# A change to a kernel

A Trainium2 kernel in raw Bass. Each change is traced through the code before it is run; then its result is given, and at the end why.

## The inputs

The reference program's inputs, by name, type and shape:

~~~text
x: float32 [4, 256, 256]
ctx_2048: float32 [4, 256, 256]
L0_attn_ln_g: float32 [256]
L0_attn_ln_b: float32 [256]
L0_attn_Wq: float32 [256, 256]
L0_attn_bq: float32 [256]
L0_attn_Wk: float32 [256, 256]
L0_attn_bk: float32 [256]
L0_attn_Wv: float32 [256, 256]
L0_attn_bv: float32 [256]
L0_attn_Wo: float32 [256, 256]
L0_attn_bo: float32 [256]
L0_ffn_router_w: float32 [32, 256]
L0_ffn_w_gate: float32 [32, 256, 96]
L0_ffn_w_up: float32 [32, 256, 96]
L0_ffn_w_down: float32 [32, 96, 256]
~~~

## The kernel

This version passes the check below. Parts that the changes do not touch are left out, as marked.

~~~python
from contextlib import ExitStack
import concourse.bass as bass
from concourse import mybir
F32 = mybir.dt.float32
F32R = mybir.dt.float32r
BF16 = mybir.dt.bfloat16
F16 = mybir.dt.float16
U32 = mybir.dt.uint32
ALU = mybir.AluOpType
ACT = mybir.ActivationFunctionType
AX = mybir.AxisListType
P = 128
NB, S, D = 4, 256, 256
T = NB * S
NT = T // P
KT = D // P
HALF = T // 2
NH, DH = 16, 16
NPAIR = NH // 2
ROWS = 64
MAXROW = 3 * DH
VW = DH + 1
EPS = 1e-5
FP8_MAX, ACT_FLOOR, W_FLOOR = 448.0, 1e-4, 1e-6
NE, TOPK, NI = 32, 8, 96
GE = 4
GROUPS = NE // GE
GW = GE * NI
CH = GW // P
PERIOD = 2
NEG = -1e30
C_ID, C_QH, C_QL, C_KH, C_KL, C_MS, C_MT, C_ONE = range(8)
LAG = 11
STEPS = 54
AT = {"N": 0, "A": 0, "W": 1, "Q": 4, "X": 5, "Y": 8, "R": 9}
def host_constants():
# ... lines 37 to 54 left out
    c[:, C_ONE * P + 2:] = np.arange(P)[:, None] // 32 == np.arange(4)
    return c
def decoder_layer(nc, consts, x, ctx_2048, ln_g, ln_b, Wq, bq, Wk, bk, Wv, bv, Wo, bo,
                  router_w, w_gate, w_up, w_down, out):
    routing_dram = nc.dram_tensor("routing_t", [NE, T], F32).ap()
# ... lines 60 to 62 left out
    def sb(name, shape, dt, over=None):
        size = {BF16: 2, F16: 2}.get(dt, 4)
        for s in shape[1:]:
            size *= s
        at = (cursor[0] + 31) // 32 * 32 if over is None else over
        cursor[0] = at + size if over is None else cursor[0]
        address[name] = at
        return nc.alloc_sbuf_tensor_at(name, shape, dt, offset=at)
    cst = sb("cst", [P, C_ONE * P + 6], F32)
    R = sb("R", [P, 4, 4, P], F32R)
# ... lines 73 to 91 left out
    cq = sb("cq", [P, 2 * NB, D], BF16)
    cqt = sb("cqt", [P, NB, KT, D], BF16)
    wam = sb("wam", [P, 6, 16], F32)
    xam = sb("xam", [P, NB, 5, 4], F32)
# ... lines 96 to 139 left out
    sg = sb("sg", [P, 2, T], F32)
    tg = sb("tg", [P, 2, T], F32)
    hf = sb("hf", [P, 2, T], F32)
    hh = sb("hh", [P, 2, T], F32R)
    hl = sb("hl", [P, 2, T], F32R)
    yt = sb("yt", [P, KT, T], F32)
    wT_sb = sb("wT_sb", [NE, T], F32)
    ident = cst[:, C_ID * P:(C_ID + 1) * P]
    with ExitStack() as ctx:
        ps = ctx.enter_context(nc.psum_tensor("ps", [P, 8, 512], F32))
        def sem(name):
            return ctx.enter_context(nc.semaphore(name))
        SB = ps[:, 0:2, :]
        TB = ps[:, 2:4, :]
        OB = ps[:, 4:6, :]
        M0, M1 = 6, 7
        d_const, d_par, d_bias, d_ctx, d_rw = (sem(n) for n in ("d_const", "d_par", "d_bias", "d_ctx", "d_rw"))
        d_x = [sem(f"d_x{b}") for b in range(NB)]
        d_w = [sem(f"d_w{i}") for i in range(4)]
        d_max = [sem(f"d_max{b}") for b in range(NB)]
        d_wst = [sem(f"d_wst{i}") for i in range(2)]
        d_wb = [sem(f"d_wb{i}") for i in range(2)]
        d_rt, d_out = sem("d_rt"), sem("d_out")
        cvt = sem("cvt")
        names = ("ah al atp av_ready avt_n bias_x cab car cev cs1 cs2 cs3 cs4 csb csc csf ctp down e_ready ers "
                 "exs fin ftp gate ghi glo hhi hlo hmul lg lmxs mng mnl mtp pff ph16 phh pj pl16 pll prb qam qev "
                 "qs1 qs2 qs3 qs4 qsb qsc qsf qtp reps rev rev2 rin rp rtp rwt s_max s_ready silu t_ready tmul "
                 "tps up vsub v3 vev vpj whi wlo wo wrs wrts wss wte wtp wus x1 x2 xmm xscs yev yh yl ytp yzero "
                 "zff zh zl ztp").split()
        g = {n: sem("s_" + n) for n in names}
        ln_bn, ln_ag, ln_ri, ln_rs, ln_zn = ([sem(f"ln{i}_{n}") for i in range(3)]
                                             for n in ("bn", "ag", "ri", "rs", "zn"))
        block = ctx.enter_context(nc.Block())
        def bs(b):
            return slice(b * S, (b + 1) * S)
        def rows_of(step, name):
            b = step - (LAG + 9) - AT[name]
            return b // 8 if b >= 0 and b % 8 == 0 and b // 8 < NB else None
        def load_group(sp, n, buf):
            for k, w in enumerate((w_gate, w_up)):
                for kt in range(KT):
                    sp.dma_start(wstage[:, buf, k, kt * GW:(kt + 1) * GW].rearrange("p (e i) -> p e i", e=GE),
                                 w[bass.ds(n * GE, GE), kt * P:(kt + 1) * P, :].rearrange("e p i -> p e i")
                                 ).then_inc(d_wst[buf], 16)
            sp.dma_start(wstage[:, buf, 2, :].rearrange("p (c d) -> p c d", c=CH),
                         w_down.rearrange("e i d -> (e i) d")[bass.ds(n * GW, GW), :]
                         .rearrange("(c p) d -> p c d", p=P)).then_inc(d_wst[buf], 16)
        def load_routing(sp, n, buf):
            for c in range(CH):
                lo = c * P
                while lo < (c + 1) * P:
                    e = lo // NI
                    hi = min((e + 1) * NI, (c + 1) * P)
                    sp.dma_start(wb[lo - c * P:hi - c * P, buf, c, :],
                                 routing_dram[bass.ds(n * GE + e, 1), :].partition_broadcast(hi - lo)
                                 ).then_inc(d_wb[buf], 16)
                    lo = hi
        WB_DMAS = 6
        WST_DMAS = 5
        def heads(v):
            return v.rearrange("p (h d) -> p h d", h=NH)
        def value_part(act, t, i):
            o = t % 2
            if i == 0:
                act.wait_ge(g["vev"], t + 1)
            else:
                act.wait_ge(g["vsub"], 2 * t + i)
            src = vf[:, o] if i == 0 else vr[:, o, i - 1]
            act.activation(vs[:, t, :, i, 0:DH], heads(src), ACT.Copy).then_inc(g["v3"], 1)
        def value_rest(pool, t, i):
            o = t % 2
            pool.wait_ge(g["v3"], 3 * t + i + 1)
            src = vf[:, o] if i == 0 else vr[:, o, 0]
            pool.tensor_tensor(heads(vr[:, o, i]), heads(src), vs[:, t, :, i, 0:DH], ALU.subtract
                               ).then_inc(g["vsub"], 1)
        def rsqrt(pool, ln, b):
            pool.wait_ge(ln_ri[ln], b + 1)
            t = slice(2 * b, 2 * b + 2)
            pool.tensor_tensor(rstd[:, ln, t], rs_in[:, ln, t], cst_half.to_broadcast([P, 2]), ALU.pow
                               ).then_inc(ln_rs[ln], 1)
        def split_lo(pool, n, buf, part):
            pool.wait_ge(g["ghi"], 3 * n + part + 1)
            pool.tensor_tensor(gl[:, buf, part], wstage[:, buf, part], gh[:, buf, part].bitcast(F32), ALU.subtract
                               ).then_inc(g["glo"], 1)
        def pool_experts(pool):
            for part in range(3):
                split_lo(pool, 0, 0, part)
            def period(i, last):
                for pg in range(PERIOD):
                    n = i * PERIOD + pg
                    pool.wait_ge(d_wb[pg], (i + 1) * (16 * WB_DMAS))
                    for c in range(CH):
                        for h in range(2):
# ... lines 233 to 236 left out
                            pool.tensor_tensor(tg[:, j, hs], sg[:, j, hs], wb[:, pg, c, hs], ALU.mult
                                               ).then_inc(g["tmul"], 1)
                        if not (last and pg == PERIOD - 1):
                            split_lo(pool, n + 1, 1 - pg, c)
            with pool.Fori(0, GROUPS // PERIOD - 1) as i:
                period(i, False)
            period(GROUPS // PERIOD - 1, True)
        def bf16_bank(bank):
            return ps[:, bank, 0:256].bitcast(BF16)
        def project_bank(u):
            return u % 2 if u < 4 else 2 + u % 2
        def stack_bank(u, lp):
            return 2 + lp if u < 4 else 4 + lp % 2
        def stack_evac(eng, u, which_eng, which_pair=None):
            half, which, mt = u // 4, u % 4 // 2, u % 2
            dst = kst if which else qst
            for lp in range(which_eng, 4, 2):
                if which_pair not in (None, lp // 2):
                    continue
                k = 4 * u + lp
                eng.wait_ge(g["rp"], k + 1)
                o = dst[:, 4 * mt + lp, half * HALF:(half + 1) * HALF]
                i = ps[:, stack_bank(u, lp), :]
                one = cst[:, C_ONE * P:C_ONE * P + 1]
                if which_eng == 0:
                    if which:
                        ins = eng.activation(o, i, ACT.Identity, bias=one)
                    else:
                        ins = eng.activation(o, i, ACT.Copy)
                    ins.then_inc(g["rev"], 1)
                else:
                    if which:
                        ins = eng.tensor_scalar(o, i, one, None, ALU.add)
                    else:
                        ins = eng.tensor_copy(o, i)
                    ins.then_inc(g["rev2"], 1)
        def act_experts(act):
            def period(i):
                for pg in range(PERIOD):
                    for c in range(CH):
# ... lines 277 to 282 left out
                        for h in range(2):
                            hs = slice(h * HALF, (h + 1) * HALF)
                            act.wait_ge(g["hmul"], n * 2 + (h + 1))
                            act.activation(hh[:, j, hs], hf[:, j, hs], ACT.Copy).then_inc(g["hhi"], 1)
            with act.Fori(0, GROUPS // PERIOD) as i:
                period(i)
        def pe_experts(pe, f32_product):
            ks = range(KT)
            def hidden(n, buf, c, first=False):
                for h in range(2):
                    hs = slice(h * HALF, (h + 1) * HALF)
                    for part, done in ((0, "silu"), (1, "hmul")):
                        if not first:
                            pe.wait_ge(g[done], (n - 1) * 2 + (h + 1))
                        cs = [slice(k * GW + c * P, k * GW + (c + 1) * P) for k in ks]
                        f32_product(ps[:, 2 * part + h, :], [gh[:, buf, part, s] for s in cs],
                                    [gl[:, buf, part, s] for s in cs], [zth[:, k, hs] for k in ks],
                                    [ztl[:, k, hs] for k in ks], True, True
                                    ).then_inc(g["gate" if part == 0 else "up"], 1)
            def output(n, buf, c):
                j = (buf * CH + c) % 2
                for h in range(2):
                    hs = slice(h * HALF, (h + 1) * HALF)
                    pe.wait_ge(g["hhi"], n * 2 + (h + 1))
                    pe.wait_ge(g["hlo"], n * 2 + (h + 1))
                    for k in ks:
                        w = slice(c * D + k * P, c * D + (k + 1) * P)
                        mm = f32_product(ps[:, 4 + 2 * k + h, :], [gh[:, buf, 2, w]], [gl[:, buf, 2, w]],
                                         [hh[:, j, hs]], [hl[:, j, hs]], False, True)
                mm.then_inc(g["down"], 1)
            def weights(n, part):
                pe.wait_ge(g["ghi"], n * 3 + (part + 1))
                pe.wait_ge(g["glo"], n * 3 + (part + 1))
# ... lines 316 to 326 left out
            def period(i, last):
                for pg in range(PERIOD):
                    for c in range(CH):
                        grp = i * PERIOD + pg
                        n = grp * CH + c
                        if not (last and pg == PERIOD - 1 and c == CH - 1):
                            if c == CH - 1:
                                weights(grp + 1, 1)
                                hidden(n + 1, 1 - pg, 0)
                            else:
                                hidden(n + 1, pg, c + 1)
                        if c == 0:
# ... lines 339 to 343 left out
        def quant_scales(dve, am, floor, ready, s_safe, s_scale, n):
            src = am[:, 1, :] if ready == "car" else am[:, 0, :]
            dve.wait_ge(g[ready], n)
            dve.tensor_scalar(am[:, 2, :], src, floor, None, ALU.max).then_inc(g[s_safe], 1)
            dve.wait_ge(g[s_safe], 3 * n - 2)
            dve.tensor_scalar(am[:, 3, :], am[:, 2, :], 1.0 / FP8_MAX, None, ALU.mult).then_inc(g[s_safe], 1)
            dve.reciprocal(am[:, 0, :], am[:, 2, :]).then_inc(g[s_safe], 1)
            dve.wait_ge(g[s_safe], 3 * n)
            dve.tensor_scalar(am[:, 4, :], am[:, 0, :], FP8_MAX, None, ALU.mult).then_inc(g[s_scale], 1)
            dve.wait_ge(g[s_scale], n)
        def round_step(dve, src, dst, s_exp, s_magic, n):
            dve.tensor_scalar(dst.bitcast(U32), src.bitcast(U32), 0x7F800000, None, ALU.bitwise_and
                              ).then_inc(g[s_exp], 1)
            dve.wait_ge(g[s_exp], n)
            dve.tensor_scalar(dst, dst, 2.0 ** -6, 1.5 * 2.0 ** 20, ALU.max, ALU.mult).then_inc(g[s_magic], 1)
# ... lines 359 to 384 left out
        def split_hi(dve, n, buf, part, i):
            dve.wait_ge(d_wst[buf], (i + 1) * (16 * WST_DMAS))
            dve.tensor_copy(gh[:, buf, part], wstage[:, buf, part]).then_inc(g["ghi"], 1)
        def dve_experts(dve):
            for part in range(3):
                split_hi(dve, 0, 0, part, 0)
            def period(i, last):
                for pg in range(PERIOD):
                    for c in range(CH):
# ... lines 394 to 401 left out
                        for h in range(2):
                            hs = slice(h * HALF, (h + 1) * HALF)
                            dve.wait_ge(g["hhi"], n * 2 + (h + 1))
                            dve.tensor_tensor(hl[:, j, hs], hf[:, j, hs], hh[:, j, hs].bitcast(F32), ALU.subtract
                                              ).then_inc(g["hlo"], 1)
                        if not (last and pg == PERIOD - 1):
                            if c == 0:
                                dve.wait_ge(g["down"], (i * PERIOD + pg) * CH + 1)
                            split_hi(dve, 0, 1 - pg, c, i if pg == 0 else i + 1)
            with dve.Fori(0, GROUPS // PERIOD - 1) as i:
                period(i, False)
# ... lines 413 to 448 left out
            for b in range(NB):
                sp.wait_ge(g["fin"], b + 1)
                sp.dma_start(out[b].rearrange("(t p) d -> p t d", p=P), xs[:, 2 * b:2 * b + 2, :]).then_inc(d_out, 16)
            sp.wait_ge(d_out, 16 * NB)
        @block.gpsimd
        def _(pool):
            pool.memset(zeros_bf[:, :], 0.0).then_inc(g["yzero"], 1)
            pool.memset(vs[:, :, :, 0, DH:VW], 1.0).then_inc(g["yzero"], 1)
            pool.memset(vs[:, :, :, 1:3, DH:VW], 0.0).then_inc(g["yzero"], 1)
            pool.wait_ge(d_const, 16)
            rsqrt(pool, 0, 0)
            for b in range(NB):
                if b + 1 < NB:
                    rsqrt(pool, 0, b + 1)
                pool.wait_ge(g["zh"], b + 1)
                pool.tensor_tensor(ztl[:, :, bs(b)], zf[:, b % 2], zth[:, :, bs(b)].bitcast(F32), ALU.subtract
                                   ).then_inc(g["zl"], 1)
            pool.wait_ge(g["yzero"], 3)
            for i in (2, 3):
                pool.wait_ge(g["whi"], i + 1)
                pool.tensor_tensor(wl[:, i], wraw[:, i], wh[:, i].bitcast(F32), ALU.subtract).then_inc(g["wlo"], 1)
            pool.wait_ge(g["cab"], 1)
            pool.partition_all_reduce(wam[:, 1, :], wam[:, 0, :], P, bass.bass_isa.ReduceOp.max).then_inc(g["car"], 1)
            cw4 = cw[:, :, :].rearrange("p a (k c) -> p (a k) c", c=P)
            cm4 = cm[:, :, :].rearrange("p a (k c) -> p (a k) c", c=P)
            for t in range(2):
                for i in range(2):
                    value_rest(pool, t, i)
            pool.wait_ge(g["csc"], 1)
            pool.tensor_tensor(cw4, cw4, wam[:, 4, :].unsqueeze(2).to_broadcast([P, 16, P]), ALU.mult
                               ).then_inc(g["cs1"], 1)
            for t in range(2, 4):
                for i in range(2):
                    value_rest(pool, t, i)
            for step in range(STEPS):
                if step < 8 and step % 2 == 1:
                    for i in range(2):
                        value_rest(pool, 4 + step // 2, i)
                if step == 1:
                    pool.wait_ge(g["cs3"], 1)
                    pool.wait_ge(g["cs1"], 1)
                    pool.tensor_tensor(cw4, cw4, cm4, ALU.add).then_inc(g["cs4"], 1)
                if step == 3:
                    pool.wait_ge(g["cs4"], 1)
                    pool.tensor_tensor(cq[:, :, :].rearrange("p a (k c) -> p (a k) c", c=P), cw4, cm4, ALU.subtract
                                       ).then_inc(g["csb"], 1)
                if 8 <= step < 8 + NT:
                    if step == 8:
                        pool.wait_ge(d_bias, 32)
                        pool.wait_ge(ln_zn[0], NT)
                    pool.tensor_tensor(xs[:, step - 8], xs[:, step - 8], bob[:, :], ALU.add
                                       ).then_inc(g["bias_x"], 1)
                m = step - LAG
                if 0 <= m < NB * NPAIR:
                    pool.wait_ge(g["ph16"], m + 1)
                    pool.tensor_tensor(ptl[:, m % 2], pt[:, m % 2], pth[:, m % 2], ALU.subtract
                                       ).then_inc(g["pl16"], 1)
                for name, ln in (("W", 1), ("X", 2)):
                    b = rows_of(step, name)
                    if b is not None:
                        rsqrt(pool, ln, b)
            pool_experts(pool)
        @block.scalar
        def _(act):
            act.dma_start(cst[:, :], consts).then_inc(d_const, 16)
            for i, v in enumerate((ln_g, ln_b, bq, bk)):
                act.dma_start(prow[2 * i:2 * i + 2, :], v.rearrange("(t p) -> t p", p=P)).then_inc(d_par, 16)
            for dst, v in ((bvb, bv), (bob, bo)):
                act.dma_start(dst[:, :], v.rearrange("(a n) -> a n", a=1).partition_broadcast(P)).then_inc(d_bias, 16)
            act.dma_start(rw_sb[:, :], router_w).then_inc(d_rw, 16)
            act.wait_ge(g["rtp"], 1)
            act.activation(par[:, :], ps[:, M1, KT * NE:KT * NE + 8], ACT.Copy).then_inc(g["rwt"], 1)
            act.activation(rwt[:, :, :], ps[:, M1, 0:KT * NE].rearrange("p (k e) -> p k e", k=KT), ACT.Copy
                           ).then_inc(g["rwt"], 1)
            for i in range(4):
                act.wait_ge(d_w[i], 16)
                act.activation(wh[:, i], wraw[:, i], ACT.Copy).then_inc(g["whi"], 1)
            for b in range(NB):
                act.wait_ge(g["zff"], 2 * b + 2)
                act.activation(zth[:, :, bs(b)], zf[:, b % 2], ACT.Copy).then_inc(g["zh"], 1)
            act.wait_ge(g["rwt"], 1)
            def projected(u):
                which, mt = u % 4 // 2, u % 2
                act.wait_ge(g["pj"], u + 1)
                if u >= 2:
                    act.wait_ge(g["pll"], u - 1)
                act.activation(pf[:, u % 2], ps[:, project_bank(u), :], ACT.Identity,
                               bias=par[:, 4 + 2 * which + mt:5 + 2 * which + mt]).then_inc(g["pff"], 1)
            def stacked(u):
                for i in range(3):
                    value_part(act, u, i)
                    if i < 2:
                        stack_evac(act, u, 0, i)
            for u in range(4):
                projected(u)
                if u >= 1:
                    stacked(u - 1)
            stacked(3)
            for step in range(STEPS):
                if step < 8:
                    if step % 2 == 0:
                        projected(4 + step // 2)
                    else:
                        stacked(4 + step // 2)
                if step == 8:
                    for e in range(NB):
                        act.wait_ge(g["ctp"], e + 1)
                        act.activation(cqt[:, e].rearrange("p k n -> p (k n)"), bf16_bank(M0), ACT.Copy
                                       ).then_inc(g["cev"], 1)
                if step % 8 == 0 and 1 <= step // 8 <= NB:
                    b = step // 8 - 1
                    act.wait_ge(g["mtp"], b + 1)
                    if b >= 2:
                        act.wait_ge(d_max[b - 2], 128)
                    act.activation(mneg[:, b % 2, 0, :], ps[0:2 * NH, M1, 0:P], ACT.Copy, scale=-1.0
                                   ).then_inc(g["mng"], 1)
                m = step - LAG
                if 0 <= m < NB * NPAIR:
                    act.wait_ge(g["t_ready"], m + 1)
                    if m >= 2:
                        act.wait_ge(g["pl16"], m - 1)
                    act.activation(pt[:, m % 2], TB[:, :, P:512], ACT.Exp, scale=DH ** -0.5).then_inc(g["e_ready"], 1)
                    act.wait_ge(g["e_ready"], m + 1)
                    if m >= 2:
                        act.wait_ge(g["av_ready"], m - 1)
                    act.activation(pth[:, m % 2], pt[:, m % 2], ACT.Copy).then_inc(g["ph16"], 1)
                b = rows_of(step, "A")
                if b is not None:
                    act.wait_ge(g["atp"], b + 1)
                    act.activation(zth[:, :, bs(b)], ps[:, M0, :].rearrange("p (k s) -> p k s", k=KT), ACT.Copy
                                   ).then_inc(g["ah"], 1)
                b = rows_of(step, "Q")
                if b is not None:
                    act.wait_ge(g["qtp"], b + 1)
                    act.activation(xqt[:, b % 2].rearrange("p k s -> p (k s)"), bf16_bank(M0), ACT.Copy
                                   ).then_inc(g["qev"], 1)
                b = rows_of(step, "Y")
                if b is not None:
                    act.wait_ge(g["ytp"], b + 1)
                    act.activation(zth[:, :, bs(b)], ps[:, M0, :].rearrange("p (k s) -> p k s", k=KT), ACT.Copy
                                   ).then_inc(g["yh"], 1)
                b = rows_of(step, "R")
                if b is not None:
                    act.wait_ge(g["lmxs"], b + 1)
                    for t in range(2):
                        act.activation(ex[:, 2 * b + t], ps[:, M1, t * NE:(t + 1) * NE], ACT.Exp,
                                       bias=lmx[:, 2 * b + t:2 * b + t + 1],
                                       accum_out=esum[:, 2 * b + t:2 * b + t + 1]).then_inc(g["exs"], 1)
            for h in range(2):
                act.wait_ge(g["wtp"], h + 1)
                act.activation(wT_sb[:, h * HALF:(h + 1) * HALF], ps[0:NE, M0 + h, :], ACT.Copy).then_inc(g["wte"], 1)
            act_experts(act)
            for k in range(KT):
                for h in range(2):
                    if k + h == 0:
                        act.wait_ge(g["down"], GROUPS * CH + 1)
                    act.activation(yt[:, k, h * HALF:(h + 1) * HALF], ps[:, 4 + 2 * k + h, :], ACT.Copy
                                   ).then_inc(g["yev"], 1)
        @block.tensor
        def _(pe):
            last_read = {}
            def take(bank, reader, count):
                if bank in last_read:
                    pe.wait_ge(*last_read[bank])
                last_read[bank] = (g[reader], count)
            def f32_product(dst, lh, ll, rh, rl, first, last, check=False):
                n = len(lh)
                for k in range(n):
                    for j, (a, b) in enumerate(((lh[k], rh[k]), (lh[k], rl[k]), (ll[k], rh[k]))):
                        mm = pe.matmul(dst, a, b, start=first and k == 0 and j == 0,
                                       stop=last and k == n - 1 and j == 2, skip_group_check=True)
                return mm
            pe.wait_ge(d_const, 16)
            pe.wait_ge(d_rw, 16)
# ... lines 623 to 627 left out
            for b in range(NB):
# ... lines 629 to 635 left out
                mm.then_inc(g["ztp"], 1)
            def project(u):
                half, which, mt = u // 4, u % 4 // 2, u % 2
                if u % 4 == 0:
                    pe.wait_ge(g["zl"], 2 * half + 2)
                    pe.wait_ge(g["zh"], 2 * half + 2)
                if u < 4 and mt == 0:
                    pe.wait_ge(g["whi"], which + 1)
                    pe.wait_ge(cvt, which + 1)
                if u in (4, 5):
                    pe.wait_ge(g["rev" if u == 4 else "rev2"], 7)
                if u >= 2:
                    pe.wait_ge(g["pff"], u - 1)
                ks = range(KT)
                hs = slice(half * HALF, (half + 1) * HALF)
                ms = slice(mt * P, (mt + 1) * P)
                f32_product(ps[:, project_bank(u), :], [wh[:, which, k, ms] for k in ks], [wl[:, which, k, ms] for k in ks],
                            [zth[:, k, hs] for k in ks], [ztl[:, k, hs] for k in ks], True, True
                            ).then_inc(g["pj"], 1)
            def stack(u):
                which = u % 4 // 2
                if u == 0:
                    pe.wait_ge(cvt, 9)
                    pe.wait_ge(g["zff"], 2 * NB)
                pe.wait_ge(g["pll"], u + 1)
                for lp in range(4):
                    k = 4 * u + lp
                    if k >= 4:
                        pe.wait_ge(g["rev" if lp % 2 == 0 else "rev2"],
                                   2 * (u - 1) + lp // 2 + 1 if u < 4 else 2 * u + lp // 2)
                    bank = stack_bank(u, lp)
                    pe.matmul(ps[:, bank, :], R[:, lp, 2 * which], ph[:, u % 2], start=True, stop=False)
                    pe.matmul(ps[:, bank, :], R[:, lp, 2 * which + 1], pl[:, u % 2], start=False, stop=True
                              ).then_inc(g["rp"], 1)
            def values(t):
                take(M0 + t % 2, "vev", t + 1)
                if t == 0:
                    pe.wait_ge(g["whi"], 3)
                    pe.wait_ge(g["wlo"], 1)
                ks = range(KT)
                ts = slice(t * P, (t + 1) * P)
                f32_product(ps[:, M0 + t % 2, 0:D], [zth[:, k, ts] for k in ks], [ztl[:, k, ts] for k in ks],
                            [wh[:, 2, k] for k in ks], [wl[:, 2, k] for k in ks], True, True
                            ).then_inc(g["vpj"], 1)
            project(0)
            for u in range(4):
                if u < 3:
                    project(u + 1)
                values(u)
                stack(u)
            def scores(n):
                b, hp = n // NPAIR, n % NPAIR
                if n in (0, 16):
                    pe.wait_ge(g["rev"], 8 if n == 0 else 16)
                    pe.wait_ge(g["rev2"], 8 if n == 0 else 16)
                if n:
                    pe.wait_ge(g["s_max"], 2 * n)
                for a in range(2):
                    rs = slice(ROWS * a, ROWS * (a + 1))
                    for qt in range(2):
                        c0 = b * S + qt * P
                        pe.matmul(SB[:, a, qt * S:(qt + 1) * S], qst[rs, hp, c0:c0 + P], kst[rs, hp, bs(b)],
                                  start=(qt == 0), stop=False, skip_group_check=True)
                for a in range(2):
                    blocks = SB[:, a, :].rearrange("p (n c) -> p n c", c=P)[:, 0:4:3, :]
                    mm = pe.matmul(blocks, ident_bf[:, :], mask_s[:, :, :], start=False, stop=True,
                                   skip_group_check=True)
                mm.then_inc(g["s_ready"], 1)
# ... lines 704 to 715 left out
                        pe.matmul(TB[:, a, half * S:(half + 1) * S], kst[rs, hp, c0:c0 + P], qst[rs, hp, bs(b)],
                                  start=(half == 0), stop=False, skip_group_check=True)
                for a in range(2):
                    mm = pe.matmul(TB[:, a, P:P + 2 * P], ident_bf[:, :],
                                   mask_t[:, :, :].rearrange("p n c -> p (n c)"), start=False, stop=True,
                                   skip_group_check=True)
                mm.then_inc(g["t_ready"], 1)
            def attend(m):
                b, hp = m // NPAIR, m % NPAIR
                pe.wait_ge(g["ph16"], m + 1)
                pe.wait_ge(g["pl16"], m + 1)
                if hp == 0 and b:
                    pe.wait_ge(g["avt_n"], 2 * b)
                if m == 0:
                    pe.wait_ge(g["v3"], 3 * NT)
                    pe.wait_ge(g["rev"], 16)
                    pe.wait_ge(g["rev2"], 16)
                for a in range(2):
                    h = 2 * hp + a
                    for qt, kt, blk in ((0, 0, 1), (1, 0, 2), (1, 1, 0)):
                        for j, prob in enumerate((pth, ptl)):
                            for i in range(3):
                                mm = pe.matmul(OB[:, qt, h * VW:(h + 1) * VW],
                                               prob[:, m % 2, a, blk * P:(blk + 1) * P],
                                               vs[:, 2 * b + kt, h, i, :],
                                               start=(h == 0 and kt == 0 and j == 0 and i == 0),
                                               stop=True, skip_group_check=True)
                mm.then_inc(g["av_ready"], 1)
            for step in range(STEPS):
                if step % 8 == 0 and 1 <= step // 8 <= NB:
                    b = step // 8 - 1
                    take(M1, "mnl", b + 1)
                    pe.wait_ge(g["s_max"], 2 * NPAIR * (b + 1))
                    pe.transpose(ps[0:2 * NH, M1, 0:P], mx[:, b].rearrange("p q h -> p (q h)"), ident
                                 ).then_inc(g["mtp"], 1)
                u = 4 + step // 2
                if step < 8 and step % 2 == 0:
                    project(u)
                if step < NB * NPAIR:
                    scores(step)
                if step < 8 and step % 2 == 1:
                    values(u)
                    stack(u)
                if step == 8:
                    pe.wait_ge(g["csb"], 1)
                    for e in range(NB):
                        take(M0, "cev", e + 1)
                        for kb in range(KT):
                            for nb in range(2):
                                mm = pe.transpose(bf16_bank(M0)[:, kb * D + nb * P:kb * D + (nb + 1) * P],
                                                  cq[:, 2 * e + nb, kb * P:(kb + 1) * P], ident_bf[:, :])
                        mm.then_inc(g["ctp"], 1)
                if 0 <= step - LAG < NB * NPAIR:
                    scores_t(step - LAG)
                if 0 <= step - LAG - 1 < NB * NPAIR:
                    attend(step - LAG - 1)
                b = rows_of(step, "A")
                if b is not None:
                    take(M0, "al", b + 1)
                    pe.wait_ge(g["avt_n"], 2 * b + 2)
                    for t in range(2):
                        for k in range(KT):
                            mm = pe.transpose(ps[:, M0, k * S + t * P:k * S + (t + 1) * P],
                                              avn[:, 2 * b + t, k * P:(k + 1) * P], ident)
                    mm.then_inc(g["atp"], 1)
                b = rows_of(step, "W")
                if b is not None:
                    take(M1, "x1", b + 1)
                    if b == 0:
                        pe.wait_ge(g["whi"], 4)
                        pe.wait_ge(g["wlo"], 2)
                    pe.wait_ge(g["ah"], b + 1)
                    pe.wait_ge(g["al"], b + 1)
                    ks = range(KT)
                    for t in range(2):
                        ts = slice((2 * b + t) * P, (2 * b + t + 1) * P)
                        mm = f32_product(ps[:, M1, t * D:(t + 1) * D], [zth[:, k, ts] for k in ks],
                                         [ztl[:, k, ts] for k in ks], [wh[:, 3, k] for k in ks],
                                         [wl[:, 3, k] for k in ks], t == 0, True)
                    mm.then_inc(g["wo"], 1)
                b = rows_of(step, "Q")
                if b is not None:
                    take(M0, "qev", b + 1)
                    pe.wait_ge(g["qsb"], b + 1)
                    for t in range(2):
                        for k in range(KT):
                            mm = pe.transpose(bf16_bank(M0)[:, k * S + t * P:k * S + (t + 1) * P],
                                              xqb[:, b % 2, 2 * t + k], ident_bf[:, :])
                    mm.then_inc(g["qtp"], 1)
                b = rows_of(step, "X")
                if b is not None:
                    pe.wait_ge(g["qev"], b + 1)
                    if b == 0:
                        pe.wait_ge(g["cev"], NB)
                    for t in range(2):
                        take(M0 + t, "x2", 8 * b + 6 + 2 * t)
                        for k in range(KT):
                            mm = pe.matmul(ps[:, M0 + t, k * D:(k + 1) * D], xqt[:, b % 2, k, t * P:(t + 1) * P],
                                           cqt[:, b, k], start=(k == 0), stop=True, skip_group_check=True)
                        mm.then_inc(g["xmm"], 1)
                b = rows_of(step, "Y")
                if b is not None:
                    take(M0, "yl", b + 1)
                    pe.wait_ge(ln_zn[2], 2 * b + 2)
                    for t in range(2):
                        for k in range(KT):
                            mm = pe.transpose(ps[:, M0, k * S + t * P:k * S + (t + 1) * P],
                                              zs[:, 2 * b + t, k * P:(k + 1) * P], ident)
                    mm.then_inc(g["ytp"], 1)
                b = rows_of(step, "R")
                if b is not None:
                    take(M1, "exs", 2 * b + 2)
                    pe.wait_ge(g["yh"], b + 1)
                    pe.wait_ge(g["yl"], b + 1)
                    for t in range(2):
                        ts = slice((2 * b + t) * P, (2 * b + t + 1) * P)
                        for j, z in enumerate((zth, ztl)):
                            for k in range(KT):
                                mm = pe.matmul(ps[:, M1, t * NE:(t + 1) * NE], z[:, k, ts].bitcast(F32), rwt[:, k],
                                               start=(t == 0 and j == 0 and k == 0), stop=True,
                                               skip_group_check=True)
                    mm.then_inc(g["lg"], 1)
            for h in range(2):
                take(M0 + h, "wte", h + 1)
                pe.wait_ge(g["wrts"], 4 * (h + 1))
                for t in range(4):
                    mm = pe.transpose(ps[0:NE, M0 + h, t * P:(t + 1) * P], wrt[:, 4 * h + t, :], ident)
                mm.then_inc(g["wtp"], 1)
            pe_experts(pe, f32_product)
# ... lines 845 to 852 left out
        def _(dve):
            dve.wait_ge(d_const, 16)
            def stats_of(ln, b):
                for t in (2 * b, 2 * b + 1):
                    dve.bn_stats(stats[:, ln, t], xs[:, t]).then_inc(ln_bn[ln], 1)
                dve.wait_ge(ln_bn[ln], 2 * b + 2)
                for t in (2 * b, 2 * b + 1):
                    dve.bn_aggr(mv[:, ln, t], stats[:, ln, t]).then_inc(ln_ag[ln], 1)
                dve.wait_ge(ln_ag[ln], 2 * b + 2)
                m, a = (1.0 + EPS, EPS * EPS) if ln == 0 else (1.0, EPS)
                dve.tensor_scalar(rs_in[:, ln, 2 * b:2 * b + 2], mv[:, ln, 2 * b:2 * b + 2, 1], m, a,
                                  ALU.mult, ALU.add).then_inc(ln_ri[ln], 1)
            def normalise(ln, b):
                dve.wait_ge(ln_rs[ln], b + 1)
                for t in (2 * b, 2 * b + 1):
                    dve.tensor_scalar(zs[:, t], xs[:, t], mv[:, ln, t, 0:1], rstd[:, ln, t:t + 1],
                                      ALU.subtract, ALU.mult).then_inc(ln_zn[ln], 1)
# ... lines 870 to 883 left out
            def scaled(b):
                dve.wait_ge(g["ztp"], b + 1)
                if b >= 2:
                    dve.wait_ge(g["zl"], b - 1)
                for k in range(KT):
                    dve.tensor_scalar(zf[:, b % 2, k], OB[:, b % 2, k * S:(k + 1) * S], par[:, k:k + 1],
                                      par[:, 2 + k:3 + k], ALU.mult, ALU.add).then_inc(g["zff"], 1)
# ... lines 891 to 899 left out
            dve.wait_ge(d_bias, 32)
            def values_out(t):
                dve.wait_ge(g["vpj"], t + 1)
                if t >= 2:
                    dve.wait_ge(g["vsub"], 2 * (t - 1))
                dve.tensor_tensor(vf[:, t % 2], ps[:, M0 + t % 2, 0:D], bvb[:, :], ALU.add).then_inc(g["vev"], 1)
            def projected(u):
                dve.wait_ge(g["pff"], u + 1)
                if u >= 2:
                    dve.wait_ge(g["rp"], 4 * (u - 1))
                dve.tensor_copy(ph[:, u % 2], pf[:, u % 2]).then_inc(g["phh"], 1)
                dve.wait_ge(g["phh"], u + 1)
                dve.tensor_tensor(pl[:, u % 2], pf[:, u % 2], ph[:, u % 2].bitcast(F32), ALU.subtract
                                  ).then_inc(g["pll"], 1)
            for u in range(4):
                projected(u)
                values_out(u)
                stack_evac(dve, u, 1)
                if u == 1:
                    quant_scales(dve, wam, W_FLOOR, "car", "csf", "csc", 1)
                if u == 3:
                    dve.wait_ge(g["cs1"], 1)
                    round_step(dve, cw[:, :, :], cm[:, :, :], "cs2", "cs3", 1)
            for step in range(STEPS):
                if step % 8 == 0 and 1 <= step // 8 <= NB:
                    b = step // 8 - 1
                    dve.wait_ge(g["mng"], b + 1)
                    dve.scalar_tensor_tensor(out=mneg[:, b % 2, 1, :], in0=ps[0:2 * NH, M1, 0:P], scalar=-1.0,
                                             in1=mneg[:, b % 2, 0, :].bitcast(F32), op0=ALU.mult, op1=ALU.subtract
                                             ).then_inc(g["mnl"], 1)
                if step < NB * NPAIR:
                    n = step
                    b, hp = n // NPAIR, n % NPAIR
                    dve.wait_ge(g["s_ready"], n + 1)
                    dve.tensor_reduce(mx[:, b, 0, 2 * hp:2 * hp + 2], SB[:, :, 0:P], AX.X, ALU.max
                                      ).then_inc(g["s_max"], 1)
                    dve.tensor_reduce(mx[:, b, 1, 2 * hp:2 * hp + 2], SB[:, :, S:2 * S], AX.X, ALU.max
                                      ).then_inc(g["s_max"], 1)
                if step < 8:
                    if step % 2 == 0:
                        projected(4 + step // 2)
                    else:
                        values_out(4 + step // 2)
                        stack_evac(dve, 4 + step // 2, 1)
                b = rows_of(step, "N")
                if b is not None:
                    dve.wait_ge(g["av_ready"], NPAIR * (b + 1))
                    o4 = OB[:, :, 0:NH * VW].rearrange("p q (h w) -> p q h w", w=VW)
                    dve.reciprocal(rinv[:, b], o4[:, :, :, DH]).then_inc(g["rin"], 1)
                    dve.wait_ge(g["rin"], b + 1)
                    for q in range(2):
                        dve.tensor_tensor(avn[:, 2 * b + q, :].rearrange("p (h d) -> p h d", h=NH),
                                          o4[:, q, :, 0:DH],
                                          rinv[:, b, q].unsqueeze(2).to_broadcast([P, NH, DH]), ALU.mult
                                          ).then_inc(g["avt_n"], 1)
                b = rows_of(step, "A")
                if b is not None:
                    dve.wait_ge(g["ah"], b + 1)
                    dve.tensor_tensor(ztl[:, :, bs(b)], ps[:, M0, :].rearrange("p (k s) -> p k s", k=KT),
                                      zth[:, :, bs(b)].bitcast(F32), ALU.subtract).then_inc(g["al"], 1)
                b = rows_of(step, "W")
                if b is not None:
                    dve.wait_ge(g["wo"], b + 1)
                    if b == 0:
                        dve.wait_ge(g["bias_x"], NT)
                        dve.wait_ge(g["pj"], 8)
                    dve.tensor_tensor(xs[:, 2 * b:2 * b + 2, :], ps[:, M1, :].rearrange("p (t d) -> p t d", t=2),
                                      xs[:, 2 * b:2 * b + 2, :], ALU.add).then_inc(g["x1"], 1)
                    dve.wait_ge(g["x1"], b + 1)
                    stats_of(1, b)
                    normalise(1, b)
                    dve.wait_ge(ln_zn[1], 2 * b + 2)
                    z4 = zs[:, 2 * b:2 * b + 2, :].rearrange("p t (k c) -> p (t k) c", c=P)
                    xa = xam[:, b]
                    dve.tensor_reduce(xa[:, 0, :], z4, AX.X, ALU.max, apply_absolute_value=True).then_inc(g["qam"], 1)
                    quant_scales(dve, xa, ACT_FLOOR, "qam", "qsf", "qsc", b + 1)
                    o = b % 2
                    dve.tensor_tensor(xq1[:, o], z4, xa[:, 4, :].unsqueeze(2).to_broadcast([P, 4, P]), ALU.mult
                                      ).then_inc(g["qs1"], 1)
# ... lines 979 to 990 left out
                b = rows_of(step, "X")
                if b is not None:
                    dve.wait_ge(g["xscs"], 2 * b + 2)
                    for kb in range(KT):
                        if kb:
                            dve.wait_ge(g["x2"], 8 * b + 4)
                        for t in range(2):
                            if kb == 0:
                                dve.wait_ge(g["xmm"], 2 * b + t + 1)
                            for nb in range(2):
                                xo = xs[:, 2 * b + t, nb * P:(nb + 1) * P]
                                ins = dve.scalar_tensor_tensor(
                                    out=xo, in0=ps[:, M0 + t, kb * D + nb * P:kb * D + (nb + 1) * P],
                                    scalar=xsc[:, b, 2 * t + kb, nb:nb + 1], in1=xo, op0=ALU.mult, op1=ALU.add)
                                ins.then_inc(g["x2"], 1)
# ... lines 1006 to 1008 left out
                b = rows_of(step, "Y")
                if b is not None:
                    dve.wait_ge(g["yh"], b + 1)
                    dve.tensor_tensor(ztl[:, :, bs(b)], ps[:, M0, :].rearrange("p (k s) -> p k s", k=KT),
                                      zth[:, :, bs(b)].bitcast(F32), ALU.subtract).then_inc(g["yl"], 1)
                b = rows_of(step, "R")
                if b is not None:
                    route(dve, b)
            dve_experts(dve)
# ... lines 1018 to 1021 left out
def kernel(**inputs):
# ... lines 1023 to 1031 left out
    args = [nc.dram_tensor("in_consts", arrays["in_consts"].shape, _mybir.dt.float32, kind="ExternalInput").ap()]
    for name in names:
        a = _np.ascontiguousarray(inputs[name])
        arrays["in_" + name] = a
        args.append(nc.dram_tensor("in_" + name, a.shape, _mybir.dt.from_np(a.dtype), kind="ExternalInput").ap())
    args.append(nc.dram_tensor("out_x", (NB, S, D), _mybir.dt.float32, kind="ExternalOutput").ap())
    decoder_layer(nc, *args)
    r = _run(nc, [arrays], core_ids=[0])
    return r.results[0]["out_x"]
~~~

## The check

Each version is built for the chip and then run in the instruction-level simulator with its race detector on. The run must end, and the outputs must be finite and agree with the reference within bounds. A version can fail by a data race, a semaphore race, a deadlock, NaN or inf, wrong values, a read of memory that it has not written, or a refusal by the build. The simulator fills memory that was never written with NaN and refuses most reads of bytes that still belong to an earlier tile.

## Change 1, to the kernel above

~~~diff
--- before.py
+++ after.py
@@ -172,6 +172,8 @@
         block = ctx.enter_context(nc.Block())
         def bs(b):
             return slice(b * S, (b + 1) * S)
+        def unit_of(step, phase):
+            return 4 + step // 3 if step < 12 and step % 3 == phase else None
         def rows_of(step, name):
             b = step - (LAG + 9) - AT[name]
             return b // 8 if b >= 0 and b % 8 == 0 and b // 8 < NB else None
@@ -481,9 +483,9 @@
                 for i in range(2):
                     value_rest(pool, t, i)
             for step in range(STEPS):
-                if step < 8 and step % 2 == 1:
+                if unit_of(step, 2) is not None:
                     for i in range(2):
-                        value_rest(pool, 4 + step // 2, i)
+                        value_rest(pool, unit_of(step, 2), i)
                 if step == 1:
                     pool.wait_ge(g["cs3"], 1)
                     pool.wait_ge(g["cs1"], 1)
@@ -545,11 +547,6 @@
                     stacked(u - 1)
             stacked(3)
             for step in range(STEPS):
-                if step < 8:
-                    if step % 2 == 0:
-                        projected(4 + step // 2)
-                    else:
-                        stacked(4 + step // 2)
                 if step == 8:
                     for e in range(NB):
                         act.wait_ge(g["ctp"], e + 1)
@@ -562,6 +559,13 @@
                         act.wait_ge(d_max[b - 2], 128)
                     act.activation(mneg[:, b % 2, 0, :], ps[0:2 * NH, M1, 0:P], ACT.Copy, scale=-1.0
                                    ).then_inc(g["mng"], 1)
+                if unit_of(step, 0) is not None:
+                    projected(unit_of(step, 0))
+                if unit_of(step, 1) is not None:
+                    stack_evac(act, unit_of(step, 1), 0)
+                if unit_of(step, 2) is not None:
+                    for i in range(3):
+                        value_part(act, unit_of(step, 2), i)
                 m = step - LAG
                 if 0 <= m < NB * NPAIR:
                     act.wait_ge(g["t_ready"], m + 1)
@@ -748,14 +752,14 @@
                     pe.wait_ge(g["s_max"], 2 * NPAIR * (b + 1))
                     pe.transpose(ps[0:2 * NH, M1, 0:P], mx[:, b].rearrange("p q h -> p (q h)"), ident
                                  ).then_inc(g["mtp"], 1)
-                u = 4 + step // 2
-                if step < 8 and step % 2 == 0:
-                    project(u)
+                if unit_of(step, 0) is not None:
+                    project(unit_of(step, 0))
                 if step < NB * NPAIR:
                     scores(step)
-                if step < 8 and step % 2 == 1:
-                    values(u)
-                    stack(u)
+                if unit_of(step, 1) is not None:
+                    stack(unit_of(step, 1))
+                if unit_of(step, 2) is not None:
+                    values(unit_of(step, 2))
                 if step == 8:
                     pe.wait_ge(g["csb"], 1)
                     for e in range(NB):
@@ -935,12 +939,12 @@
                                       ).then_inc(g["s_max"], 1)
                     dve.tensor_reduce(mx[:, b, 1, 2 * hp:2 * hp + 2], SB[:, :, S:2 * S], AX.X, ALU.max
                                       ).then_inc(g["s_max"], 1)
-                if step < 8:
-                    if step % 2 == 0:
-                        projected(4 + step // 2)
-                    else:
-                        values_out(4 + step // 2)
-                        stack_evac(dve, 4 + step // 2, 1)
+                if unit_of(step, 0) is not None:
+                    projected(unit_of(step, 0))
+                if unit_of(step, 1) is not None:
+                    stack_evac(dve, unit_of(step, 1), 1)
+                if unit_of(step, 2) is not None:
+                    values_out(unit_of(step, 2))
                 b = rows_of(step, "N")
                 if b is not None:
                     dve.wait_ge(g["av_ready"], NPAIR * (b + 1))
~~~

### Trace

1. The diff, hunk by hunk.
 - New helper `unit_of(step, phase)`: units 4 to 7, three steps each, over steps 0 to 11 instead of 0 to 7.
 - Pool: `value_rest` moves to phase 2 (buffers `vr`, `vs`; semaphores `v3`, `vsub`).
 - ACT, removal: the `projected`/`stacked` block at the head of each step goes.
 - ACT, addition: after the `step == 8` block and the `mng` block come `projected` (phase 0), `stack_evac` (phase 1) and `value_part` (phase 2).
 - PE: `project` at phase 0, `stack` at phase 1, `values` at phase 2. Banks are 2/3, 4/5 and 6/7; semaphores `pj`, `rp`, `vpj`, and the `take` bookkeeping.
 - DVE: `projected`, `stack_evac` and `values_out` at phases 0, 1 and 2 (`pff`, `phh`, `pll`, `rev2`, `vev`).

2. Schedule by hand. `unit_of(0,0)=4`, `unit_of(1,1)=4`, `unit_of(2,2)=4`. Unit 5 takes steps 3, 4, 5, unit 6 takes 6, 7, 8, and unit 7 takes 9, 10, 11. At step 12 the helper gives None. Each unit is processed once per engine and in order, so the counts `pj`, `rp`, `vpj`, `vev` keep their totals. Unit 4 is falsy nowhere.

3. Bank reuse for `project` and `stack`. `project(4)` at step 0 writes bank 2 after `rev` >= 7, and `project(5)` at step 3 writes bank 3 after `rev2` >= 7. Those two counts cover `stack(3)` lp 0 and lp 1, the last early stacks in banks 2 and 3. `stack(4)` lp 0 writes bank 4 after `rev` >= 8, lp 2 after `rev` >= 9. For unit 7, lp 0 waits `rev` >= 14, which is unit 6's second ACT evacuation. These lines are unchanged and the unit order is unchanged, so both banks stay guarded.

4. Do later users of TB and OB overtake unit 7? `scores_t(0)` comes at step 11 and writes banks 2 and 3; its opening lines are partly left out. `project(7)` fills bank 3 at step 9, and `stack(7)` at step 10 waits `pll` >= 8. `pll` 8 follows the DVE's wait `pff` >= 8, which ACT raises when its read of bank 3 completes. PE has therefore passed the read before step 11. `attend(0)` at step 12 waits `rev` 16, `rev2` 16 and `v3` 24, so banks 4 and 5 and all of `vs` are finished. `scores(16)` waits both evacuation counts at 16, and steps 10 and 11 come earlier. No overlap is left here.

5. The value chain for unit 4. PE `values(4)` at step 2 takes bank 6 and raises `vpj` to 5. DVE `values_out(4)` waits `vsub` >= 6 and raises `vev` to 5. ACT `value_part(4, 0)` waits `vev` >= 5; Pool `value_rest(4, 0)` waits `v3` >= 13 and raises `vsub` to 9; ACT part 1 waits `vsub` >= 9. Pool's step 1 work waits `cs3` and `cs1`, both raised before the step loop. The chain moves forward. Unit 5 at step 5 does the same on bank 7, giving `vev` 6.

6. Step 8 is where a third of unit 6 now meets other users of bank 6. Counts reached before it: `vev` is 6, since `values_out(0..5)` have run; `s_max` is 16 after DVE step 7.
 PE, in code order at step 8:
 - `take(M1, "mnl", 1)` waits `vev` >= 6, then `s_max` >= 16, then the transpose raises `mtp` to 1.
 - `scores(8)` waits `s_max` >= 16 and issues.
 - `values(6)`: `take(M0 + t % 2, "vev", t + 1)` waits `vev` >= 5 and records `last_read[6] = (vev, 7)`; the matmuls raise `vpj` to 7.
 - `step == 8` block: wait `csb` >= 1, then `take(M0, "cev", 1)` for e = 0, which emits a wait on the recorded pair, `vev` >= 7, before any transpose that leads to `ctp` 1.

7. Who raises `vev` to 7? Only `dve.tensor_tensor(vf[:, t % 2], ...).then_inc(g["vev"], 1)` in `values_out`, with t = 6, called at DVE step 8. The DVE's step 8 opens with `dve.wait_ge(g["mng"], b + 1)`, b = 0, so `mng` >= 1. After that come `scalar_tensor_tensor`, the two `tensor_reduce` of `scores(8)`, and only then `values_out(unit_of(8, 2))`. So the DVE must see `mng` 1 first.

8. Who raises `mng` to 1? ACT at step 8, in the `step % 8 == 0` block, after `act.wait_ge(g["mtp"], 1)`. In front of that block stands `if step == 8: for e in range(NB): act.wait_ge(g["ctp"], e + 1)`. Each engine's stream is in order and blocked by its own waits, so ACT must see `ctp` 1 to 4 before it issues the `mng` activation. `ctp` 1 is the PE increment that sits behind `vev` >= 7.

9. Closing the loop: PE waits `vev` 7 from the DVE; the DVE waits `mng` 1 from ACT; ACT waits `ctp` 1 from PE. Could anything else break it? `take` is called at build time in PE order, and `values(6)` precedes the `step == 8` block in the new text, so the recorded pair is (`vev`, 7), not an older one. Pool cannot help: its `value_rest(6)` waits `v3` >= 19, which ACT raises only after the same ACT block. In the version before the change `values(6)` ran at step 5 and `values_out(6)` at DVE step 5, so that wait was met before step 8. Now all three engines stop there.

10. Remaining places, briefly. `values(7)` at step 11 takes bank 7 after `mnl` >= 1, and `mnl` follows `mng`, so both readers of the maxima transpose are covered. ACT's `qev`, `yh` and later uses of bank 6 lie beyond step 12. Pool's bias adds from step 8 write `xs` only. The new helper adds no memory and every operand is of a kind already used. The omitted `scores_t` lines do not affect the cycle.

11. Weighing. The races examined before step 8 close on printed waits. The three-way wait at step 8 depends on no timing, so every schedule reaches it. The forecast is a hang at step 8: PE on `vev` 7, DVE on `mng` 1, ACT on `ctp` 1, with Pool stuck behind ACT.

Verdict before the run: it deadlocks (chance of passing: 2 in 100).

### Result

The version deadlocked.

~~~text
DeadlockException: Deadlock detected!
simulate(): machine quiescent with 53 timeline(s) still parked — deadlock:
  core 0 I-134: parked on SemWait { wait: SyncWait { sync_type: semaphore, id: 156, ant_name: Some("s_mnl"), wait_mode: sem_ge_imm, wait_value: Some(1), wait_reg: None }, receive_overhead_ns: 0 }
  core 0 I-1434: parked on SemWait { wait: SyncWait { sync_type: semaphore, id: 191, ant_name: Some("s_vev"), wait_mode: sem_ge_imm, wait_value: Some(7), wait_reg: None }, receive_overhead_ns: 29 }
~~~

## Trying a fix

Steps 6 to 9 found this cycle. I-1434's s_vev wait for 7 is PE's before the cq transposes. I-134's s_mnl wait for 1 likely stands in left-out lines and follows from missing mng. The other parked timelines are not shown. ACT must raise mng before waiting on ctp.

~~~diff
--- before.py
+++ after.py
@@ -548,9 +548,4 @@
             stacked(3)
             for step in range(STEPS):
-                if step == 8:
-                    for e in range(NB):
-                        act.wait_ge(g["ctp"], e + 1)
-                        act.activation(cqt[:, e].rearrange("p k n -> p (k n)"), bf16_bank(M0), ACT.Copy
-                                       ).then_inc(g["cev"], 1)
                 if step % 8 == 0 and 1 <= step // 8 <= NB:
                     b = step // 8 - 1
@@ -560,4 +555,9 @@
                     act.activation(mneg[:, b % 2, 0, :], ps[0:2 * NH, M1, 0:P], ACT.Copy, scale=-1.0
                                    ).then_inc(g["mng"], 1)
+                if step == 8:
+                    for e in range(NB):
+                        act.wait_ge(g["ctp"], e + 1)
+                        act.activation(cqt[:, e].rearrange("p k n -> p (k n)"), bf16_bank(M0), ACT.Copy
+                                       ).then_inc(g["cev"], 1)
                 if unit_of(step, 0) is not None:
                     projected(unit_of(step, 0))
~~~

ACT can now raise mng on mtp alone. The DVE then reaches values_out(6), whose vpj 7 and vsub 10 are available, and raises vev 7, so PE can raise ctp and ACT can answer with cev. No count or memory size changes, and bank 6 still passes from DVE to PE to ACT. The remaining risk is a buffer overlay or wait in left-out lines that the longer unit schedule disturbs. Chance of passing: 88 in 100.

The patched version passed the check.

The run confirms that the cycle is gone and that no second fault shows in the stretched schedule; the patched version was not run on a chip. The patch cures the fault: it adds no wait and keeps the three-step units. It gives up only the old order on ACT, where the `cqt` copies came before the `mng` copy. By the code, emitting PE's `step == 8` block before `values(6)` would also do (not run).

## Why change 1 failed

The deciding rule comes from the code: each engine's stream is in order, so a wait holds back every later increment of that engine, and a cycle of such waits never ends. Before the change, unit 6 was over before step 8, which kept `take`'s recorded wait out of any cycle. A chip would hang too; the Trainium skill's page "Debugging Trainium Hangs" names unsatisfiable semaphore waits as a cause.

The trace in hindsight. The forecast was right, and by the real cause; steps 6 to 9 decided it. The message confirms the `vev` wait; the other two edges come from the code.

The counts in those steps recompute: `s_max` 16, `vev` 6 before step 8, `v3` 19 for `value_rest` of unit 6.

Step 4 noted that the opening lines of `scores_t` are partly left out; the cycle does not depend on them, since `scores_t(0)` comes at step 11. The pass of the patched version shows no other fault in the new schedule under the simulator.

To carry over. When work is spread over later steps of hand-synchronised engine streams, list for each fixed-step block what now precedes it on every engine, and follow the waits, including those that a bookkeeping helper such as `take` emits, for a cycle.
